# A change to a kernel

A Trainium2 kernel in raw Bass. Each change is traced through the code before it is run; then its result is given, and at the end why.

## The inputs

The reference program's inputs, by name, type and shape:

~~~text
L0_attn_x: float32 [8, 256, 128]
L0_attn_w_qkv: float32 [384, 128]
L0_attn_w_out: float32 [128, 128]
L0_ffn_router_w: float32 [128, 8]
L0_ffn_w_in: float32 [8, 128, 128]
L0_ffn_b_in: float32 [8, 128]
L0_ffn_w_out: float32 [8, 128, 128]
L0_ffn_b_out: float32 [8, 128]
~~~

## The kernel

This version passes the check below. Parts that the changes do not touch are left out, as marked.

~~~python
import concourse.bass as bass
from concourse import mybir
from contextlib import ExitStack
F32 = mybir.dt.float32
F32R = mybir.dt.float32r
BF16 = mybir.dt.bfloat16
ALU = mybir.AluOpType
ACT = mybir.ActivationFunctionType
X_AXIS = mybir.AxisListType.X
P = 128
B = 8
T = 256
E = 128
H = 16
D = E // H
NX = 8
PARTS = 3
PRODUCTS = ((0, 1), (0, 0), (0, 2), (1, 0), (1, 1), (2, 0))
ROWS = len(PRODUCTS) * D
KROWS = ROWS + PARTS
GB = 32
PAIRS = H // 2
QUADS = H // 4
TILES = B * T // P
CH = 512
CT = CH // P
NCH = B * T // CH
VW = 32
SCALE = 1.0 / float(D) ** 0.5
EPS = 1e-5
LOAD_WARM_UP = 8
WARM_UP = 30
MASKED = -(2.0 ** 100)
TWO_BF16_ONES = 1.0019378662109375
STACKS = 4
TURN_MAX, VALUES, S2, PV = 8, 12, 11, 15
COPY_O, TURN_O, TURN_ATTN, PROJECT_OUT, TURN_X1, LOGITS = 22, 23, 25, 26, 30, 31
PROJECT_QK = -14
LAST_S1, LAST_S2 = 8 * B - 1, 8 * B - 1 + S2
SCORE_JOBS = {0: (False, 0), 1: (True, 0), 2: (True, 2), 4: (False, 4), 5: (True, 4), 6: (True, 6)}
JOBS = 2 * len(SCORE_JOBS)
def batch_at(slot, offset):
    b, r = divmod(slot - offset, 8)
    return b if r == 0 and 0 <= b < B else None
def pair_at(slot):
    n = slot - S2
    return divmod(n, PAIRS) if 0 <= n < B * PAIRS else None
def quad_at(slot):
    n, r = divmod(slot - PV, 2)
    return divmod(n, QUADS) if r == 0 and 0 <= n < B * QUADS else None
def jobs_at(slot):
    b, r = divmod(slot, 8)
    if b >= B or r not in SCORE_JOBS:
        return None
    second, pair = SCORE_JOBS[r]
    return b, second, pair, b * JOBS + 2 * list(SCORE_JOBS).index(r)
def attention_moe(nc, x_t, x, wqkv_t, wout_t, router_w, w_in, b_in_t, w_out, b_out, out):
    scratch = nc.dram_tensor("scratch", [2, 2, ROWS, 2, PAIRS * T], BF16, kind="Internal").ap()
    with ExitStack() as ctx:
        def sb(name, shape, dt=F32):
            return ctx.enter_context(nc.sbuf_tensor(name, shape, dt))
        def sem(name):
            return ctx.enter_context(nc.semaphore(name))
        score_bank = [ctx.enter_context(nc.psum_tensor(f"score_bank{i}", [P, 512], F32)) for i in range(3)]
        st = ctx.enter_context(nc.psum_tensor("st", [P, 2, 512], F32))
        o_bank = ctx.enter_context(nc.psum_tensor("o_bank", [P, 512], F32))
        misc = [ctx.enter_context(nc.psum_tensor(f"misc{i}", [P, 512], F32)) for i in range(2)]
# ... lines 68 to 71 left out
        ident_bf = sb("ident_bf", [P, P], BF16)
# ... lines 73 to 88 left out
        x_t_sb = sb("x_t_sb", [P, B * T])
        x_sb = sb("x_rows", [P, TILES, E])
        parts = [sb(f"parts{i}", [P, PARTS, 2, T], BF16) for i in range(2)]
        qs = [sb(f"qs{i}", [P, PAIRS, T], BF16) for i in range(STACKS)]
        ks = [sb(f"ks{i}", [P, PAIRS, T], BF16) for i in range(STACKS)]
        v_sb = [sb(f"v{i}", [P, 2, H, VW]) for i in range(2)]
        max_parts = [sb(f"max_parts{i}", [P, 2, 2, PARTS, PAIRS]) for i in range(2)]
        max_t = sb("max_t", [2 * PARTS * PAIRS, T], BF16)
        probs = [sb(f"probs{g}", [P, 3, 4, P]) for g in range(QUADS)]
        o_t = sb("o_t", [P, 2, T])
        inv_sum = sb("inv_sum", [P, 2, H])
# ... lines 100 to 124 left out
        y_sb = sb("y_sb", [P, CT, E])
        qkv_w_loaded, out_w_loaded, moe_w_loaded = sem("qkv_w_loaded"), sem("out_w_loaded"), sem("moe_w_loaded")
        router_loaded = sem("router_loaded")
        first_stacked = [sem(f"first_stacked{i}") for i in range(2)]
        x_t_loaded = [sem(f"x_t_loaded{i}") for i in range(5)]
        x_loaded = [sem(f"x_loaded{i}") for i in range(B // 2)]
        base_ready, consts_ready, half_ready = sem("base_ready"), sem("consts_ready"), sem("half_ready")
        idle_zeroed, ones_ready = sem("idle_zeroed"), sem("ones_ready")
        v_zeroed, v_ones = sem("v_zeroed"), sem("v_ones")
        qk_projected, v_projected = sem("qk_projected"), sem("v_projected")
        part_top, part_rest, part_mid, part_low = sem("part_top"), sem("part_rest"), sem("part_mid"), sem("part_low")
        scratch_written = [sem(f"scratch_written{i}") for i in range(2)]
        stacked = [sem(f"stacked{i}") for i in range(STACKS)]
        max_stacked = [sem(f"max_stacked{i}") for i in range(STACKS)]
# ... lines 139 to 141 left out
        max_turned, max_copied = sem("max_turned"), sem("max_copied")
        st_ready, exp_done, masked, pv_done = sem("st_ready"), sem("exp_done"), sem("masked"), sem("pv_done")
# ... lines 144 to 161 left out
        EARLY, LATE = slice(0, TILES // 2), slice(TILES // 2, TILES)
        def upper_half(ap):
            return ap.bitcast(BF16)[:, :, :, :, 1::2]
        def stacks_in(b):
            return b // STACKS + (b % STACKS > 0)
        def projection_bank(b):
            return misc[1] if b == 1 else misc[0]
        @block.sync
        def _(sp):
            def copies(b, operand, part):
                places = [c for c, product in enumerate(PRODUCTS) if product[operand] == part]
                step = places[1] - places[0]
                at = scratch.offset + ((b % 2 * 2 + operand) * len(PRODUCTS) + places[0]) * E * T
                sp.dma_start(bass.AP(scratch.tensor, at, [[T, P], [step * E * T, len(places)], [1, T]]),
                             parts[b % 2][:, part, operand, :].unsqueeze(1).to_broadcast([P, len(places), T])).then_inc(scratch_written[b % 2], 16)
            def write_parts(b):
                if b >= 2:
                    if b == 2:
                        sp.wait_ge(first_stacked[0], 64)
                        sp.wait_ge(first_stacked[1], 64)
                    else:
                        sp.wait_ge(stacked[(b - 2) % STACKS], 64 * stacks_in(b - 2))
                sp.wait_ge(part_top, b + 1)
                copies(b, 0, 0)
                copies(b, 1, 0)
                sp.wait_ge(part_mid, b + 1)
                copies(b, 0, 1)
                copies(b, 1, 1)
                sp.wait_ge(part_low, b + 1)
                q_at, k_at = PRODUCTS.index((2, 0)), len(PRODUCTS) + PRODUCTS.index((0, 2))
                at = scratch.offset + (b % 2 * 2 * len(PRODUCTS) + q_at) * E * T
                sp.dma_start(bass.AP(scratch.tensor, at, [[T, P], [(k_at - q_at) * E * T, 2], [1, T]]),
                             parts[b % 2][:, 2, :, :]).then_inc(scratch_written[b % 2], 16)
            def stack_first_q(half):
                pairs = slice(half * PAIRS // 2, (half + 1) * PAIRS // 2)
                for r in range(2):
                    sp.dma_start(qs[0][64 * r:64 * r + ROWS, pairs, :],
                                 scratch[0, 0, :, r, :].rearrange("a (n t) -> a n t", n=PAIRS)[:, pairs, :]).then_inc(first_stacked[half], 16)
            def load_columns(i):
                cols = slice(2 * i * T, (2 * i + 2) * T)
                sp.dma_start(x_t_sb[:, cols], x_t[:, cols]).then_inc(x_t_loaded[1 + i], 16)
            def load_rows(i):
                tiles = slice(4 * i, 4 * i + 4)
                sp.dma_start(x_sb[:, tiles, :], x.rearrange("(n p) e -> p n e", p=P)[:, tiles, :]).then_inc(x_loaded[i], 16)
            def stack(b):
                sp.wait_ge(scratch_written[b % 2], 80 * (b // 2 + 1))
                if b >= STACKS:
                    sp.wait_ge(st_ready, PAIRS * (b - STACKS + 1))
                for i, operand in enumerate((qs, ks)):
                    for r in range(2):
                        sp.dma_start(operand[b % STACKS][64 * r:64 * r + ROWS, :, :],
                                     scratch[b % 2, i, :, r, :].rearrange("a (n t) -> a n t", n=PAIRS)).then_inc(stacked[b % STACKS], 16)
            def stack_max(b):
                sp.wait_ge(max_copied, b + 1)
                for r in range(2):
                    sp.dma_start(qs[b % STACKS][64 * r + ROWS:64 * r + KROWS, :, :],
                                 max_t[r * PARTS * PAIRS:(r + 1) * PARTS * PAIRS, :]).then_inc(max_stacked[b % STACKS], 16)
            sp.dma_start(wqkv_sb[:, :], wqkv_t).then_inc(qkv_w_loaded, 16)
            sp.dma_start(x_t_sb[:, 0:T], x_t[:, 0:T]).then_inc(x_t_loaded[0], 16)
            sp.dma_start(x_t_sb[:, T:2 * T], x_t[:, T:2 * T]).then_inc(x_t_loaded[1], 16)
            load_columns(1)
            sp.wait_ge(b_out_zeroed, 1)
            for i in range(PARTS):
                sp.dma_start(b_out_rows[i * GB:i * GB + PARTS * NX, :],
                             bass.AP(b_out.tensor, b_out.offset, [[0, PARTS], [E, NX], [1, E]])).then_inc(b_out_loaded, 16)
            write_parts(0)
            sp.wait_ge(ones_ready, 1)
            sp.wait_ge(scratch_written[0], 80)
            for half in range(2):
                stack_first_q(half)
            write_parts(1)
            sp.wait_ge(ones_ready, 2)
            stack(1)
            sp.wait_ge(ones_ready, STACKS)
            for slot in range(LAST_S1 + 2):
                b = batch_at(slot, TURN_MAX)
                if b is not None:
                    stack_max(b)
                b = batch_at(slot, PROJECT_QK + 2)
                if b is not None:
# ... lines 242 to 267 left out
        def _(pool):
# ... lines 269 to 299 left out
            def stack_b_out():
                pool.wait_ge(b_out_loaded, 16 * PARTS)
                pool.tensor_copy(b_out_part[:, :], b_out_rows[:, :]).then_inc(b_out_steps, 1)
                pool.wait_ge(b_out_steps, 1)
                pool.tensor_tensor(b_out_rest[:, :], b_out_rows[:, :], b_out_part[:, :], ALU.subtract).then_inc(b_out_steps, 1)
                pool.tensor_copy(b_out_stack[0:GB, :], b_out_rows[0:GB, :]).then_inc(b_out_steps, 1)
                pool.wait_ge(b_out_steps, 3)
                pool.tensor_copy(b_out_part[:, :], b_out_rest[:, :]).then_inc(b_out_steps, 1)
                pool.wait_ge(b_out_steps, 4)
                pool.tensor_copy(b_out_stack[GB:2 * GB, :], b_out_rest[GB:2 * GB, :]).then_inc(b_out_steps, 1)
                pool.wait_ge(b_out_steps, 5)
                pool.tensor_tensor(b_out_stack[2 * GB:3 * GB, :], b_out_rest[2 * GB:3 * GB, :], b_out_part[2 * GB:3 * GB, :],
                                   ALU.subtract).then_inc(b_out_steps, 1)
                pool.wait_ge(b_out_steps, 6)
            def split_gates(c):
                def block(a):
                    return gate_parts[:, :, :, a * NX:(a + 1) * NX]
                def thrice(ap):
                    return ap.unsqueeze(2).to_broadcast([P, CT, PARTS, NX])
# ... lines 319 to 329 left out
            def first_deviation(b):
                pool.wait_ge(moments_done, 2 * b + 2)
                if b:
                    pool.wait_ge(x1_done, 2 * b)
                pool.tensor_scalar(var_eps[:, :], moments[:, :, 1], EPS, None, ALU.add).then_inc(eps_added, 1)
                pool.wait_ge(eps_added, b + 1)
                pool.tensor_tensor(rstd[:, :], var_eps[:, :], half_power[:, 0:2], ALU.pow).then_inc(rstd_done, 1)
            def mask_probs(b, g):
                pool.wait_ge(exp_done, PAIRS * b + 2 * g + 2)
                own, other = probs[g][:, 0:3:2, :, :], probs[g][:, 1, :, :]
                pool.affine_select(out=own, in_=own, compare_op=ALU.is_ge, fill=0.0, base=0,
                                   pattern=[[0, 2], [0, 4], [1, P]], channel_multiplier=-1).then_inc(masked, 1)
                pool.affine_select(out=other, in_=other, compare_op=ALU.is_gt, fill=0.0, base=0,
                                   pattern=[[0, 4], [-1, P]], channel_multiplier=1).then_inc(masked, 1)
            stack_b_out()
            pool.wait_ge(half_ready, 1)
            for slot in range(LAST_S2 + 2):
                b = batch_at(slot, PROJECT_OUT + 1)
                if b is not None:
# ... lines 349 to 355 left out
            def second_deviation(c):
                for half in range(2):
                    two = slice(2 * half, 2 * half + 2)
                    pool.wait_ge(moments2_done, c * CT + 2 * half + 2)
                    pool.tensor_scalar(var2[:, two], moments2[:, two, 1], EPS, None, ALU.add).then_inc(eps2_added, 1)
                    pool.wait_ge(eps2_added, c * 2 + half + 1)
                    pool.tensor_tensor(rstd2[:, two], var2[:, two], half_power[:, two], ALU.pow).then_inc(rstd2_done, 1)
# ... lines 363 to 367 left out
        def _(act):
            def exponentials(b, p):
                g = p // 2
                if p % 2 == 0 and b:
                    act.wait_ge(pv_done, QUADS * (b - 1) + g + 1)
                act.wait_ge(st_ready, PAIRS * b + p + 1)
                two = slice(2 * (p % 2), 2 * (p % 2) + 2)
                nc.scalar.activation(probs[g][:, :, two, :].rearrange("p k j c -> p j k c"),
                                     st[:, :, 0:3 * P].rearrange("p j (k c) -> p j k c", k=3), ACT.Exp, scale=SCALE).then_inc(exp_done, 1)
            def take_top(b):
                act.wait_ge(qk_projected, b + 1)
                if b >= 2:
                    act.wait_ge(scratch_written[b % 2], 80 * (b // 2))
                nc.scalar.activation(parts[b % 2][:, 0, :, :], projection_bank(b)[:, :].rearrange("p (a t) -> p a t", a=2), ACT.Copy).then_inc(part_top, 1)
            def take_middle(b):
                act.wait_ge(part_rest, b + 1)
                nc.scalar.activation(parts[b % 2][:, 1, :, :], projection_bank(b)[:, :].rearrange("p (a t) -> p a t", a=2), ACT.Copy).then_inc(part_mid, 1)
            def copy_max(b):
                act.wait_ge(max_turned, b + 1)
                if b:
                    act.wait_ge(max_stacked[(b - 1) % STACKS], 32 * ((b - 1) // STACKS + 1))
                nc.scalar.activation(max_t[:, :], misc[0][0:2 * PARTS * PAIRS, :].bitcast(BF16)[:, 0:T], ACT.Copy).then_inc(max_copied, 1)
            def pad_v(b):
                act.wait_ge(v_projected, b + 1)
                if b >= 2:
                    act.wait_ge(pv_done, QUADS * (b - 1))
                else:
                    act.wait_ge(v_ones, 8)
                for kt in range(2):
                    for s in range(2):
                        dst = v_sb[b % 2][:, kt, :, (D + 1) * s:(D + 1) * s + D].rearrange("p (t s j) c -> p t s j c", t=2, s=2)[:, :, s, :, :]
                        src = misc[1][:, kt * E:(kt + 1) * E].rearrange("p (t s j c) -> p t s j c", t=2, s=2, j=4)[:, :, s, :, :]
                        nc.scalar.activation(dst, src, ACT.Copy).then_inc(v_padded, 1)
            def copy_output(b):
                act.wait_ge(pv_done, QUADS * (b + 1))
                if b:
                    act.wait_ge(o_turned, b)
                nc.scalar.activation(o_t[:, :, :], o_bank[:, :].rearrange("p (t q) -> p t q", t=2), ACT.Copy).then_inc(o_copied, 1)
            def copy_attention(b):
                act.wait_ge(attn_turned, b + 1)
                if b:
                    act.wait_ge(projected, b)
                nc.scalar.activation(attn_t[:, :], misc[0][:, 0:T], ACT.Copy).then_inc(attn_copied, 1)
            def copy_x1(b):
                act.wait_ge(x1_turned, b + 1)
                if b:
                    act.wait_ge(x1_lo_done, b)
                    act.wait_ge(logits_ready, b)
                nc.scalar.activation(x1_t[:, :], misc[0][:, 0:T], ACT.Copy).then_inc(x1_copied, 1)
            def copy_logits(b):
                act.wait_ge(logits_ready, b + 1)
                nc.scalar.activation(logits[:, 2 * b:2 * b + 2, :],
                                     misc[0][:, 0:2 * NX].rearrange("p (n e) -> p n e", n=2), ACT.Copy).then_inc(logits_copied, 1)
            def route_exponentials(tiles, k):
                act.wait_ge(route_shifted, k)
                nc.scalar.activation(route[1][:, tiles, :], route[0][:, tiles, :], ACT.Exp).then_inc(route_exp, 1)
            for b in range(2):
                take_top(b)
                take_middle(b)
            act.wait_ge(ones_ready, 1)
            act.wait_ge(scratch_written[0], 80)
            for half in range(2):
                for r in range(2):
                    pairs = slice(half * PAIRS // 2, (half + 1) * PAIRS // 2)
                    act.dma_start(ks[0][64 * r:64 * r + ROWS, pairs, :],
                                  scratch[0, 1, :, r, :].rearrange("a (n t) -> a n t", n=PAIRS)[:, pairs, :]).then_inc(first_stacked[half], 16)
            for slot in range(LAST_S2 + 1):
                n = pair_at(slot)
                if n is not None:
# ... lines 437 to 444 left out
            def gelu(c, e):
                n = c * NX + e
                act.wait_ge(hid_ready, n + 1)
                if n >= 2:
                    act.wait_ge(y_ready, n - 1)
                nc.scalar.activation(hid[e % 2][:, :], hid_bank[e % 2], ACT.Gelu_apprx_tanh,
                                     bias=b_in_sb[:, e:e + 1]).then_inc(gelu_done, 1)
            def copy_gates(c):
                act.wait_ge(gate_turned, c + 1)
                if c:
                    act.wait_ge(bias_ready, c)
                nc.scalar.activation(gate_t[:, :], gate_bank[0:PARTS * GB, :].bitcast(BF16)[:, 0:CH], ACT.Copy).then_inc(gate_copied, 1)
            def second_norm(c, n):
                if n == 0:
                    act.wait_ge(shift2_ready, c + 1)
                if n % 2 == 0 and c:
                    act.wait_ge(stored[n // 2], c * 16)
                nc.scalar.activation(y_sb[:, n, :], x1[:, c * CT + n, :], ACT.Identity, bias=shift2[:, n:n + 1], scale=rstd2[:, n:n + 1]).then_inc(y_normed, 1)
# ... lines 463 to 495 left out
        def _(dve):
            links = 0
            def link(ins, meanwhile=None):
                nonlocal links
                links += 1
                ins.then_inc(routing, 1)
                if meanwhile:
                    meanwhile()
                dve.wait_ge(routing, links)
            def route_shift(tiles, last):
                wide = row_stat[0][:, tiles].unsqueeze(2).to_broadcast([P, TILES // 2, NX])
                dve.wait_ge(logits_copied, last + 1)
                link(nc.vector.tensor_reduce(row_stat[0][:, tiles], logits[:, tiles, :], X_AXIS, ALU.max))
                nc.vector.tensor_tensor(route[0][:, tiles, :], logits[:, tiles, :], wide, ALU.subtract).then_inc(route_shifted, 1)
            def choose(tiles, k, stage, meanwhile=None):
                def wide(ap):
                    return ap[:, tiles].unsqueeze(2).to_broadcast([P, TILES // 2, NX])
                def first_largest(p, one_hot):
                    r4 = route[4][:, tiles, :]
                    link(nc.vector.tensor_reduce(row_stat[3][:, tiles], p, X_AXIS, ALU.max), meanwhile)
                    link(nc.vector.tensor_tensor(r4, p, wide(row_stat[3]), ALU.is_equal), meanwhile)
                    link(nc.vector.tensor_tensor(r4, r4, rank_w[:, tiles, :], ALU.mult), meanwhile)
                    link(nc.vector.tensor_reduce(row_stat[4][:, tiles], r4, X_AXIS, ALU.max), meanwhile)
                    link(nc.vector.tensor_tensor(one_hot, r4, wide(row_stat[4]), ALU.is_equal), meanwhile)
# ... lines 520 to 535 left out
            def take_low(b):
                p = parts[b % 2]
                dve.wait_ge(part_mid, b + 1)
                nc.vector.tensor_tensor(p[:, 2, :, :], projection_bank(b)[:, :].rearrange("p (a t) -> p a t", a=2), p[:, 1, :, :],
                                        ALU.subtract).then_inc(part_low, 1)
# ... lines 541 to 553 left out
            def split_max(b):
                part = max_parts[b % 2]
                upper = upper_half(part[:, :, :, :, :])
                dve.wait_ge(maxima, JOBS * (b + 1))
                nc.vector.tensor_tensor(part[:, :, :, 1, :], part[:, :, :, 0, :], upper[:, :, :, 0, :], ALU.subtract).then_inc(max_rested, 1)
                dve.wait_ge(max_rested, b + 1)
                nc.vector.tensor_tensor(part[:, :, :, 2, :], part[:, :, :, 1, :], upper[:, :, :, 1, :], ALU.subtract).then_inc(max_split, 1)
# ... lines 561 to 575 left out
            def first_residual(b):
                dve.wait_ge(projected, b + 1)
                dve.wait_ge(x_loaded[b // 2], 16)
                if b:
                    dve.wait_ge(x1_done, 2 * b)
                nc.vector.tensor_tensor(resid[:, :, :], misc[1][:, 0:T].rearrange("p (n e) -> p n e", n=2),
                                        x_sb[:, 2 * b:2 * b + 2, :], ALU.add).then_inc(resid_done, 1)
            def first_stats(b):
                dve.wait_ge(resid_done, b + 1)
                for n in range(2):
                    nc.vector.bn_stats(stats[:, n, :], resid[:, n, :]).then_inc(stats_done, 1)
            def first_moments(b):
                dve.wait_ge(stats_done, 2 * b + 2)
                for n in range(2):
                    nc.vector.bn_aggr(moments[:, n, :], stats[:, n, :]).then_inc(moments_done, 1)
            def first_norm(b):
                dve.wait_ge(rstd_done, b + 1)
                for n in range(2):
                    nc.vector.tensor_scalar(x1[:, 2 * b + n, :], resid[:, n, :], moments[:, n, 0:1], rstd[:, n:n + 1],
                                            ALU.subtract, ALU.mult).then_inc(x1_done, 1)
            def split_x1(b):
                cols = slice(b * T, (b + 1) * T)
                dve.wait_ge(x1_copied, b + 1)
                nc.vector.tensor_copy(x1_hi[:, cols], x1_t[:, :]).then_inc(x1_hi_done, 1)
                dve.wait_ge(x1_hi_done, b + 1)
                nc.vector.tensor_tensor(x1_lo[:, cols], x1_t[:, :], x1_hi[:, cols].bitcast(F32), ALU.subtract).then_inc(x1_lo_done, 1)
            def split_weights():
                dve.wait_ge(moe_w_loaded, 16 * 3)
                nc.vector.tensor_copy(w_in_hi[:, :, :], w_in_sb[:, :, :]).then_inc(w_hi_done, 1)
                dve.wait_ge(w_hi_done, 1)
                nc.vector.tensor_tensor(w_in_lo[:, :, :], w_in_sb[:, :, :], w_in_hi[:, :, :].bitcast(F32), ALU.subtract).then_inc(w_lo_done, 1)
            def ones_below(i):
                nc.vector.memset(ks[i][:, :, :].rearrange("p n t -> p (n t)").bitcast(F32), TWO_BF16_ONES).then_inc(ones_ready, 1)
            nc.vector.memset(idle_rows[:, :], 0.0).then_inc(idle_zeroed, 1)
            ones_below(0)
            ones_below(1)
            take_low(0)
            take_low(1)
            ones_below(2)
            ones_below(3)
            for slot in range(LAST_S2 + 1):
                b = batch_at(slot, TURN_O + 1)
                if b is not None:
# ... lines 619 to 647 left out
            def token_rows(c, n):
                return x1[:, c * CT + n, :]
            def add_share(c, e, n):
                nc.vector.scalar_tensor_tensor(token_rows(c, n), y_bank[e % 4][:, n * E:(n + 1) * E], gate[:, c * CT + n, e:e + 1],
                                               token_rows(c, n), ALU.mult, ALU.add).then_inc(y_added, 1)
            def add_tile(c, e, n):
                if n == 0:
                    dve.wait_ge(y_ready, c * NX + e + 1)
                if e == NX - 2:
                    if n == 0:
                        dve.wait_ge(bias_added, c + 1)
                elif e:
                    dve.wait_ge(y_added, c * (NX * CT) + (e - 1) * CT + n + 1)
                add_share(c, e, n)
            def add_expert(c, e):
                for n in range(CT):
                    add_tile(c, e, n)
# ... lines 665 to 675 left out
            def add_bias(c):
                dve.wait_ge(bias_ready, c + 1)
                dve.wait_ge(y_added, c * (NX * CT) + (NX - 2) * CT)
                rows = x1[:, c * CT:(c + 1) * CT, :]
                nc.vector.tensor_tensor(rows, bias_bank[:, :].rearrange("p (n e) -> p n e", n=CT), rows, ALU.add).then_inc(bias_added, 1)
            def second_stats(c, half):
                dve.wait_ge(y_added, c * (NX * CT) + (NX - 1) * CT + 2 * half + 2)
                for n in (2 * half, 2 * half + 1):
                    nc.vector.bn_stats(stats2[:, n, :], token_rows(c, n)).then_inc(stats2_done, 1)
            def second_moments(c, half):
                dve.wait_ge(stats2_done, c * CT + 2 * half + 2)
                for n in (2 * half, 2 * half + 1):
                    nc.vector.bn_aggr(moments2[:, n, :], stats2[:, n, :]).then_inc(moments2_done, 1)
            def second_norm(c, half):
                dve.wait_ge(rstd2_done, c * 2 + half + 1)
                dve.wait_ge(stored[half], c * 16)
                for n in (2 * half, 2 * half + 1):
                    nc.vector.tensor_scalar(y_sb[:, n, :], token_rows(c, n), moments2[:, n, 0:1], rstd2[:, n:n + 1],
                                            ALU.subtract, ALU.mult).then_inc(y_normed, 1)
            def second_shift(c):
                dve.wait_ge(rstd2_done, c * 2 + 2)
                nc.vector.scalar_tensor_tensor(shift2[:, :], moments2[:, :, 0], -1.0, rstd2[:, :], ALU.mult, ALU.mult).then_inc(shift2_ready, 1)
# ... lines 698 to 743 left out
        def _(pe):
            mm = nc.tensor.matmul
            def keep_warm(count):
                for _ in range(count):
                    mm(o_bank[:, :], idle_rows[:, 0:P], idle_rows[:, :], start=True, stop=True)
            def project_qk(b):
                bank = projection_bank(b)
                for a in range(2):
                    last = mm(bank[:, a * T:(a + 1) * T], wqkv_sb[:, a * E:(a + 1) * E], x_t_sb[:, b * T:(b + 1) * T],
                              start=a == 0, stop=a == 1, skip_group_check=True)
                last.then_inc(qk_projected, 1)
            def subtract_top(b):
                pe.wait_ge(part_top, b + 1)
                mm(projection_bank(b)[:, :], minus_bf[:, :], parts[b % 2][:, 0, :, :], start=False, stop=True, skip_group_check=True).then_inc(part_rest, 1)
            def project_v(b):
                if b == 1:
                    pe.wait_ge(v_padded, 4)
                elif b:
                    pe.wait_ge(resid_done, b - 1)
                for kt in range(2):
                    at = b * T + kt * P
                    last = mm(misc[1][:, kt * E:(kt + 1) * E], x_t_sb[:, at:at + P], wqkv_sb[:, 2 * E:3 * E], start=True, stop=True)
                last.then_inc(v_projected, 1)
            def scores(b, second, pair, job):
                q, k = qs[b % STACKS], ks[b % STACKS]
                heads, width = (2, 192) if second else (4, P)
                if b == 0 and job % (JOBS // 2) == 0:
                    pe.wait_ge(first_stacked[job // (JOBS // 2)], 64)
                if b and job % JOBS == 0:
                    pe.wait_ge(stacked[b % STACKS], 64 * stacks_in(b))
                for r in range(2):
                    if job + r >= 3:
                        pe.wait_ge(maxima, job + r - 2)
                    bank = score_bank[(job + r) % 3][:, 0:heads * width].rearrange("p (h c) -> p h c", h=heads)
                    rows = slice(64 * r, 64 * r + 64)
                    for half in range(2):
                        cols = slice(64 * half, 64 * half + 64)
                        if second:
                            at = bank[cols, :, :].rearrange("p h (a c) -> p h a c", a=3)[:, :, 0:3:2, :]
                            mask = edges[rows, 0:2, :].unsqueeze(1).to_broadcast([64, heads, 2, 64])
                        elif half:
                            at = bank[cols, :, 64:P]
                            mask = edges[rows, 1, :].unsqueeze(1).to_broadcast([64, heads, 64])
                        else:
                            at = bank[cols, :, :]
                            mask = edges[rows, 1:3, :].rearrange("p a c -> p (a c)").unsqueeze(1).to_broadcast([64, heads, P])
                        mm(at, ident_bf[rows, 64 * r:64 * r + 64], mask, start=True, stop=True)
                for i in range(heads):
                    for r in range(2):
                        rows = slice(64 * r, 64 * r + ROWS)
                        bank = score_bank[(job + r) % 3]
                        for half in range(2):
                            lo = 64 * half
                            if second:
                                keys, queries = slice(lo, lo + 192), slice(P + lo, P + lo + 64)
                            else:
                                keys, queries = slice(0, 64 + lo), slice(lo, lo + 64)
                            last = mm(bank[lo:lo + 64, i * width:i * width + keys.stop - keys.start], q[rows, pair + i, queries], k[rows, pair + i, keys],
                                      start=False, stop=True, skip_group_check=True)
                        if i == heads - 1:
                            last.then_inc(scores_ready, 1)
            def turned_scores(b, p):
                q, k = qs[b % STACKS], ks[b % STACKS]
                if p == 0:
                    pe.wait_ge(max_stacked[b % STACKS], 32 * (b // STACKS + 1))
                if b or p:
                    pe.wait_ge(exp_done, PAIRS * b + p)
                for kt in range(2):
                    for half in range(2):
                        for r in range(2):
                            rows, cols = slice(64 * r, 64 * r + KROWS), slice(64 * half, 64 * half + 64)
                            at = kt * P + 64 * half
                            last = mm(st[cols, r, kt * T:kt * P + T], k[rows, p, at:at + 64], q[rows, p, kt * P:T], start=True, stop=True)
                last.then_inc(st_ready, 1)
            def weigh_values(b, g):
                t, s = g // 2, g % 2
                pe.wait_ge(masked, 2 * (QUADS * b + g) + 2)
                if g == 0:
                    pe.wait_ge(v_padded, 4 * b + 4)
                    if b:
                        pe.wait_ge(o_copied, b)
                for kt in range(2):
                    for j in range(4):
                        v = v_sb[b % 2][:, kt, 4 * g + j, :]
                        rows = slice(VW * j, VW * (j + 1))
                        if kt == 0:
                            last = mm(o_bank[rows, t * T:(t + 1) * T], v, probs[g][:, 0:2, j, :], start=s == 0, stop=s == 1, skip_group_check=True)
                        else:
                            last = mm(o_bank[rows, t * T + P:(t + 1) * T], v, probs[g][:, 2, j, :], start=False, stop=s == 1, skip_group_check=True)
                last.then_inc(pv_done, 1)
            def turn_max(b):
                turned = misc[0][0:2 * PARTS * PAIRS, :].bitcast(BF16)
                if b >= 3:
                    pe.wait_ge(logits_copied, b - 2)
                elif b:
                    pe.wait_ge(part_low, b + 2)
                pe.wait_ge(max_split, b + 1)
                for n in range(2):
                    upper = upper_half(max_parts[b % 2][:, :, :, :, :])[:, n, :, :, :].rearrange("p r a n -> p (r a n)")
                    last = nc.tensor.transpose(turned[:, n * P:(n + 1) * P], upper, ident_bf[:, :])
                last.then_inc(max_turned, 1)
            def turn_output(b):
                if b + 1 < B:
                    pe.wait_ge(v_padded, 4 * b + 8)
                else:
                    pe.wait_ge(resid_done, b)
                pe.wait_ge(o_copied, b + 1)
                for n in range(2):
                    for t in range(2):
                        last = nc.tensor.transpose(misc[1][:, (2 * n + t) * P:(2 * n + t + 1) * P], o_t[:, t, n * P:(n + 1) * P], ident[:, :])
                last.then_inc(o_turned, 1)
            def turn_attention(b):
                if b + 2 < B:
                    pe.wait_ge(max_copied, b + 3)
                pe.wait_ge(normed, 4 * b + 4)
                for n in range(2):
                    last = nc.tensor.transpose(misc[0][:, n * P:(n + 1) * P], attn[:, n, :], ident[:, :])
                last.then_inc(attn_turned, 1)
            def project_out(b):
                pe.wait_ge(attn_copied, b + 1)
                for n in range(2):
                    last = mm(misc[1][:, n * E:(n + 1) * E], attn_t[:, n * P:(n + 1) * P], wout_sb[:, :], start=True, stop=True)
                last.then_inc(projected, 1)
            def turn_x1(b):
                if b + 5 < B:
                    pe.wait_ge(part_low, b + 6)
                pe.wait_ge(x1_done, 2 * b + 2)
                for n in range(2):
                    last = nc.tensor.transpose(misc[0][:, n * P:(n + 1) * P], x1[:, 2 * b + n, :], ident[:, :])
                last.then_inc(x1_turned, 1)
            def route_logits(b):
                pe.wait_ge(x1_copied, b + 1)
                for n in range(2):
                    last = mm(misc[0][:, n * NX:(n + 1) * NX], x1_t[:, n * P:(n + 1) * P], router_sb[:, :], start=True, stop=True)
                last.then_inc(logits_ready, 1)
            def first_layer(c, e):
                n = c * NX + e
                if n >= 2:
                    pe.wait_ge(gelu_done, n - 1)
                cols = slice(c * CH, (c + 1) * CH)
                for i, (w, xx) in enumerate(((w_in_lo, x1_hi), (w_in_hi, x1_lo), (w_in_hi, x1_hi))):
                    last = mm(hid_bank[e % 2], w[:, e, :], xx[:, cols], start=i == 0, stop=i == 2)
                last.then_inc(hid_ready, 1)
# ... lines 887 to 898 left out
            def turn_gates(c):
                pe.wait_ge(gate_split, c * 4 + 4)
                turned = gate_bank[0:PARTS * GB, :].bitcast(BF16)
                for n in range(CT):
                    last = nc.tensor.transpose(turned[:, n * P:(n + 1) * P], gate_parts[:, n, :, :].rearrange("p a g -> p (a g)"), ident_bf[:, :])
                last.then_inc(gate_turned, 1)
# ... lines 905 to 913 left out
            def unit(c, e):
                first_layer(c, e)
                second_layer(c, e - 1)
            pe.wait_ge(idle_zeroed, 1)
            keep_warm(LOAD_WARM_UP)
            pe.wait_ge(qkv_w_loaded, 16)
            pe.wait_ge(consts_ready, 1)
            for b in range(2):
                pe.wait_ge(x_t_loaded[b], 16)
                project_qk(b)
                subtract_top(b)
            pe.wait_ge(consts_ready, 7)
            keep_warm(WARM_UP)
            for slot in range(LAST_S2 + 1):
                n = pair_at(slot)
                if n is not None:
                    turned_scores(*n)
                elif slot < S2:
                    keep_warm(2)
                n = jobs_at(slot)
                if n is not None:
# ... lines 935 to 947 left out
                if b is not None:
                    if b % 2 == 0:
                        pe.wait_ge(x_t_loaded[1 + b // 2], 16)
                    if b == 2:
                        pe.wait_ge(part_low, 2)
                    elif b < 5:
                        pe.wait_ge(max_copied, b - 2)
                    else:
                        pe.wait_ge(attn_copied, b - 4)
# ... lines 957 to 1024 left out
_OUT = (B, T, E)
def kernel(L0_attn_x, L0_attn_w_qkv, L0_attn_w_out, L0_ffn_router_w, L0_ffn_w_in, L0_ffn_b_in, L0_ffn_w_out, L0_ffn_b_out):
# ... lines 1027 to 1049 left out
    args = [nc.dram_tensor(name, a.shape, F32, kind="ExternalInput").ap() for name, a in arrays.items()]
    args.append(nc.dram_tensor("out", (B * T, E), F32, kind="ExternalOutput").ap())
# ... lines 1052 to 1055 left out
~~~

## The check

Each version is built for the chip and then run in the instruction-level simulator with its race detector on. The run must end, and the outputs must be finite and agree with the reference within bounds. A version can fail by a data race, a semaphore race, a deadlock, NaN or inf, wrong values, a read of memory that it has not written, or a refusal by the build. The simulator fills memory that was never written with NaN and refuses most reads of bytes that still belong to an earlier tile.

## Change 1, to the kernel above

~~~diff
--- before.py
+++ after.py
@@ -29,10 +29,10 @@
 SCALE = 1.0 / float(D) ** 0.5
 EPS = 1e-5
 LOAD_WARM_UP = 8
-WARM_UP = 30
 MASKED = -(2.0 ** 100)
 TWO_BF16_ONES = 1.0019378662109375
 STACKS = 4
+PICKED = 4
 TURN_MAX, VALUES, S2, PV = 8, 12, 11, 15
 COPY_O, TURN_O, TURN_ATTN, PROJECT_OUT, TURN_X1, LOGITS = 22, 23, 25, 26, 30, 31
 PROJECT_QK = -14
@@ -89,11 +89,16 @@
         x_t_sb = sb("x_t_sb", [P, B * T])
         x_sb = sb("x_rows", [P, TILES, E])
         parts = [sb(f"parts{i}", [P, PARTS, 2, T], BF16) for i in range(2)]
-        qs = [sb(f"qs{i}", [P, PAIRS, T], BF16) for i in range(STACKS)]
-        ks = [sb(f"ks{i}", [P, PAIRS, T], BF16) for i in range(STACKS)]
+        stacks = [sb(f"stack{i}", [P, 2, PAIRS, T], BF16) for i in range(STACKS)]
+        qs = [stacks[i][:, 0, :, :] for i in range(STACKS)]
+        ks = [stacks[i][:, 1, :, :] for i in range(STACKS)]
+        pick = sb("pick", [P, 2, PARTS, PICKED, P], BF16)
+        pick_max = sb("pick_max", [P, PAIRS, 64], BF16)
+        max_places = sb("max_places", [P, PAIRS])
         v_sb = [sb(f"v{i}", [P, 2, H, VW]) for i in range(2)]
-        max_parts = [sb(f"max_parts{i}", [P, 2, 2, PARTS, PAIRS]) for i in range(2)]
-        max_t = sb("max_t", [2 * PARTS * PAIRS, T], BF16)
+        max_room = [sb(f"max_parts{i}", [P, 2, 2, 64]) for i in range(2)]
+        max_parts = [room[:, :, :, 0:PARTS * PAIRS].rearrange("p t r (a n) -> p t r a n", a=PARTS) for room in max_room]
+        max_t = [sb(f"max_t{i}", [P, T], BF16) for i in range(2)]
         probs = [sb(f"probs{g}", [P, 3, 4, P]) for g in range(QUADS)]
         o_t = sb("o_t", [P, 2, T])
         inv_sum = sb("inv_sum", [P, 2, H])
@@ -125,7 +130,10 @@
         y_sb = sb("y_sb", [P, CT, E])
         qkv_w_loaded, out_w_loaded, moe_w_loaded = sem("qkv_w_loaded"), sem("out_w_loaded"), sem("moe_w_loaded")
         router_loaded = sem("router_loaded")
-        first_stacked = [sem(f"first_stacked{i}") for i in range(2)]
+        first_stacked = sem("first_stacked")
+        pick_zeroed, picks_ready, max_picks = sem("pick_zeroed"), sem("picks_ready"), sem("max_picks")
+        picked, even_stacked, odd_stacked = sem("picked"), sem("even_stacked"), sem("odd_stacked")
+        ones_late, max_room_zeroed = sem("ones_late"), sem("max_room_zeroed")
         x_t_loaded = [sem(f"x_t_loaded{i}") for i in range(5)]
         x_loaded = [sem(f"x_loaded{i}") for i in range(B // 2)]
         base_ready, consts_ready, half_ready = sem("base_ready"), sem("consts_ready"), sem("half_ready")
@@ -162,6 +170,13 @@
         EARLY, LATE = slice(0, TILES // 2), slice(TILES // 2, TILES)
         def upper_half(ap):
             return ap.bitcast(BF16)[:, :, :, :, 1::2]
+        picked_columns = ident_bf[:, :].rearrange("p (d r n) -> p n r d", d=D, r=2)[:, 0:PICKED, :, :]
+        def pick_places(operand, part, a):
+            return pick[:, operand, part, :, :].rearrange("p n (r c) -> p n r c", r=2)[:, :, :, a * D:(a + 1) * D]
+        def picking_bank(n):
+            return (st[:, 0, :], st[:, 1, :], o_bank[:, :])[n % 3]
+        def max_stacks_in(b):
+            return b // STACKS + (b % STACKS > 0)
         def stacks_in(b):
             return b // STACKS + (b % STACKS > 0)
         def projection_bank(b):
@@ -177,8 +192,8 @@
             def write_parts(b):
                 if b >= 2:
                     if b == 2:
-                        sp.wait_ge(first_stacked[0], 64)
-                        sp.wait_ge(first_stacked[1], 64)
+                        sp.wait_ge(first_stacked, 64)
+                        sp.wait_ge(picked, PICKED)
                     else:
                         sp.wait_ge(stacked[(b - 2) % STACKS], 64 * stacks_in(b - 2))
                 sp.wait_ge(part_top, b + 1)
@@ -192,11 +207,12 @@
                 at = scratch.offset + (b % 2 * 2 * len(PRODUCTS) + q_at) * E * T
                 sp.dma_start(bass.AP(scratch.tensor, at, [[T, P], [(k_at - q_at) * E * T, 2], [1, T]]),
                              parts[b % 2][:, 2, :, :]).then_inc(scratch_written[b % 2], 16)
-            def stack_first_q(half):
-                pairs = slice(half * PAIRS // 2, (half + 1) * PAIRS // 2)
-                for r in range(2):
-                    sp.dma_start(qs[0][64 * r:64 * r + ROWS, pairs, :],
-                                 scratch[0, 0, :, r, :].rearrange("a (n t) -> a n t", n=PAIRS)[:, pairs, :]).then_inc(first_stacked[half], 16)
+            def stack_first():
+                pairs = slice(PICKED, PAIRS)
+                for i, operand in enumerate((qs, ks)):
+                    for r in range(2):
+                        sp.dma_start(operand[0][64 * r:64 * r + ROWS, pairs, :],
+                                     scratch[0, i, :, r, :].rearrange("a (n t) -> a n t", n=PAIRS)[:, pairs, :]).then_inc(first_stacked, 16)
             def load_columns(i):
                 cols = slice(2 * i * T, (2 * i + 2) * T)
                 sp.dma_start(x_t_sb[:, cols], x_t[:, cols]).then_inc(x_t_loaded[1 + i], 16)
@@ -215,7 +231,7 @@
                 sp.wait_ge(max_copied, b + 1)
                 for r in range(2):
                     sp.dma_start(qs[b % STACKS][64 * r + ROWS:64 * r + KROWS, :, :],
-                                 max_t[r * PARTS * PAIRS:(r + 1) * PARTS * PAIRS, :]).then_inc(max_stacked[b % STACKS], 16)
+                                 max_t[b % 2][64 * r:64 * r + PARTS * PAIRS, :]).then_inc(max_stacked[b % STACKS], 16)
             sp.dma_start(wqkv_sb[:, :], wqkv_t).then_inc(qkv_w_loaded, 16)
             sp.dma_start(x_t_sb[:, 0:T], x_t[:, 0:T]).then_inc(x_t_loaded[0], 16)
             sp.dma_start(x_t_sb[:, T:2 * T], x_t[:, T:2 * T]).then_inc(x_t_loaded[1], 16)
@@ -225,17 +241,16 @@
                 sp.dma_start(b_out_rows[i * GB:i * GB + PARTS * NX, :],
                              bass.AP(b_out.tensor, b_out.offset, [[0, PARTS], [E, NX], [1, E]])).then_inc(b_out_loaded, 16)
             write_parts(0)
+            write_parts(1)
             sp.wait_ge(ones_ready, 1)
             sp.wait_ge(scratch_written[0], 80)
-            for half in range(2):
-                stack_first_q(half)
-            write_parts(1)
+            stack_first()
             sp.wait_ge(ones_ready, 2)
             stack(1)
-            sp.wait_ge(ones_ready, STACKS)
+            sp.wait_ge(ones_late, 2)
             for slot in range(LAST_S1 + 2):
                 b = batch_at(slot, TURN_MAX)
-                if b is not None:
+                if b:
                     stack_max(b)
                 b = batch_at(slot, PROJECT_QK + 2)
                 if b is not None:
@@ -342,6 +357,8 @@
                 pool.affine_select(out=other, in_=other, compare_op=ALU.is_gt, fill=0.0, base=0,
                                    pattern=[[0, 4], [-1, P]], channel_multiplier=1).then_inc(masked, 1)
             stack_b_out()
+            for i in range(2, STACKS):
+                pool.memset(ks[i], 1.0).then_inc(ones_late, 1)
             pool.wait_ge(half_ready, 1)
             for slot in range(LAST_S2 + 2):
                 b = batch_at(slot, PROJECT_OUT + 1)
@@ -384,9 +401,11 @@
                 nc.scalar.activation(parts[b % 2][:, 1, :, :], projection_bank(b)[:, :].rearrange("p (a t) -> p a t", a=2), ACT.Copy).then_inc(part_mid, 1)
             def copy_max(b):
                 act.wait_ge(max_turned, b + 1)
-                if b:
-                    act.wait_ge(max_stacked[(b - 1) % STACKS], 32 * ((b - 1) // STACKS + 1))
-                nc.scalar.activation(max_t[:, :], misc[0][0:2 * PARTS * PAIRS, :].bitcast(BF16)[:, 0:T], ACT.Copy).then_inc(max_copied, 1)
+                if b == 2:
+                    act.wait_ge(st_ready, PAIRS)
+                elif b > 2:
+                    act.wait_ge(max_stacked[(b - 2) % STACKS], 32 * max_stacks_in(b - 2))
+                nc.scalar.activation(max_t[b % 2][:, :], misc[0][:, :].bitcast(BF16)[:, 0:T], ACT.Copy).then_inc(max_copied, 1)
             def pad_v(b):
                 act.wait_ge(v_projected, b + 1)
                 if b >= 2:
@@ -421,16 +440,21 @@
             def route_exponentials(tiles, k):
                 act.wait_ge(route_shifted, k)
                 nc.scalar.activation(route[1][:, tiles, :], route[0][:, tiles, :], ACT.Exp).then_inc(route_exp, 1)
+            def fill_picks():
+                act.wait_ge(pick_zeroed, 1)
+                act.wait_ge(consts_ready, 2)
+                for a, (part, _) in enumerate(PRODUCTS):
+                    nc.scalar.activation(pick_places(0, part, a), picked_columns, ACT.Copy).then_inc(picks_ready, 1)
+            def take_even(n):
+                act.wait_ge(picked, n + 1)
+                nc.scalar.activation(stacks[0][0:ROWS, :, n, :], picking_bank(n)[0:ROWS, :].rearrange("p (o t) -> p o t", o=2), ACT.Copy).then_inc(even_stacked, 1)
+            fill_picks()
             for b in range(2):
                 take_top(b)
                 take_middle(b)
             act.wait_ge(ones_ready, 1)
-            act.wait_ge(scratch_written[0], 80)
-            for half in range(2):
-                for r in range(2):
-                    pairs = slice(half * PAIRS // 2, (half + 1) * PAIRS // 2)
-                    act.dma_start(ks[0][64 * r:64 * r + ROWS, pairs, :],
-                                  scratch[0, 1, :, r, :].rearrange("a (n t) -> a n t", n=PAIRS)[:, pairs, :]).then_inc(first_stacked[half], 16)
+            for n in range(PICKED):
+                take_even(n)
             for slot in range(LAST_S2 + 1):
                 n = pair_at(slot)
                 if n is not None:
@@ -605,14 +629,33 @@
                 dve.wait_ge(w_hi_done, 1)
                 nc.vector.tensor_tensor(w_in_lo[:, :, :], w_in_sb[:, :, :], w_in_hi[:, :, :].bitcast(F32), ALU.subtract).then_inc(w_lo_done, 1)
             def ones_below(i):
-                nc.vector.memset(ks[i][:, :, :].rearrange("p n t -> p (n t)").bitcast(F32), TWO_BF16_ONES).then_inc(ones_ready, 1)
+                nc.vector.memset(ks[i].rearrange("p n t -> p (n t)").bitcast(F32), TWO_BF16_ONES).then_inc(ones_ready, 1)
+            def fill_picks():
+                dve.wait_ge(pick_zeroed, 1)
+                dve.wait_ge(consts_ready, 2)
+                for a, (_, part) in enumerate(PRODUCTS):
+                    nc.vector.tensor_copy(pick_places(1, part, a), picked_columns).then_inc(picks_ready, 1)
+                for r in range(2):
+                    lo = 64 * r
+                    places = ident_bf[64 * r:64 * r + 64, lo:lo + PARTS * PAIRS].rearrange("p (a n) -> p n a", a=PARTS)
+                    nc.vector.tensor_reduce(max_places[64 * r:64 * r + 64, :], places, X_AXIS, ALU.add).then_inc(max_picks, 1)
+                dve.wait_ge(max_picks, 2)
+                nc.vector.tensor_copy(pick_max[:, :, :], max_places[:, :].unsqueeze(2).to_broadcast([P, PAIRS, 64])).then_inc(max_picks, 1)
+            def take_odd(n):
+                dve.wait_ge(picked, n + 1)
+                nc.vector.tensor_copy(stacks[0][64:64 + ROWS, :, n, :], picking_bank(n)[64:64 + ROWS, :].rearrange("p (o t) -> p o t", o=2)).then_inc(odd_stacked, 1)
             nc.vector.memset(idle_rows[:, :], 0.0).then_inc(idle_zeroed, 1)
+            nc.vector.memset(pick[:, :, :, :, :].rearrange("p o a n c -> p (o a n c)").bitcast(F32), 0.0).then_inc(pick_zeroed, 1)
             ones_below(0)
             ones_below(1)
+            fill_picks()
+            for room in max_room:
+                nc.vector.memset(room[:, :, :, :], 0.0).then_inc(max_room_zeroed, 1)
+            dve.wait_ge(max_room_zeroed, 2)
             take_low(0)
             take_low(1)
-            ones_below(2)
-            ones_below(3)
+            for n in range(PICKED):
+                take_odd(n)
             for slot in range(LAST_S2 + 1):
                 b = batch_at(slot, TURN_O + 1)
                 if b is not None:
@@ -767,8 +810,11 @@
             def scores(b, second, pair, job):
                 q, k = qs[b % STACKS], ks[b % STACKS]
                 heads, width = (2, 192) if second else (4, P)
-                if b == 0 and job % (JOBS // 2) == 0:
-                    pe.wait_ge(first_stacked[job // (JOBS // 2)], 64)
+                if job == 0:
+                    pe.wait_ge(even_stacked, PICKED)
+                    pe.wait_ge(odd_stacked, PICKED)
+                if job == JOBS // 2:
+                    pe.wait_ge(first_stacked, 64)
                 if b and job % JOBS == 0:
                     pe.wait_ge(stacked[b % STACKS], 64 * stacks_in(b))
                 for r in range(2):
@@ -804,16 +850,25 @@
                             last.then_inc(scores_ready, 1)
             def turned_scores(b, p):
                 q, k = qs[b % STACKS], ks[b % STACKS]
-                if p == 0:
-                    pe.wait_ge(max_stacked[b % STACKS], 32 * (b // STACKS + 1))
+                if b == 0 and p == 0:
+                    pe.wait_ge(max_copied, 1)
+                    pe.wait_ge(max_picks, 3)
+                elif p == 0:
+                    pe.wait_ge(max_stacked[b % STACKS], 32 * max_stacks_in(b))
                 if b or p:
                     pe.wait_ge(exp_done, PAIRS * b + p)
                 for kt in range(2):
                     for half in range(2):
                         for r in range(2):
-                            rows, cols = slice(64 * r, 64 * r + KROWS), slice(64 * half, 64 * half + 64)
+                            rows, cols = slice(64 * r, 64 * r + (KROWS if b else ROWS)), slice(64 * half, 64 * half + 64)
                             at = kt * P + 64 * half
-                            last = mm(st[cols, r, kt * T:kt * P + T], k[rows, p, at:at + 64], q[rows, p, kt * P:T], start=True, stop=True)
+                            last = mm(st[cols, r, kt * T:kt * P + T], k[rows, p, at:at + 64], q[rows, p, kt * P:T], start=True, stop=b > 0)
+                for kt in range(2):
+                    for half in range(2):
+                        for r in range(2):
+                            if b == 0:
+                                rows, cols = slice(64 * r, 64 * r + 64), slice(64 * half, 64 * half + 64)
+                                last = mm(st[cols, r, kt * T:kt * P + T], pick_max[rows, p, :], max_t[0][rows, kt * P:T], start=False, stop=True, skip_group_check=True)
                 last.then_inc(st_ready, 1)
             def weigh_values(b, g):
                 t, s = g // 2, g % 2
@@ -831,15 +886,24 @@
                         else:
                             last = mm(o_bank[rows, t * T + P:(t + 1) * T], v, probs[g][:, 2, j, :], start=False, stop=s == 1, skip_group_check=True)
                 last.then_inc(pv_done, 1)
+            def pick_pair(n):
+                if n >= 3:
+                    pe.wait_ge(even_stacked, n - 2)
+                    pe.wait_ge(odd_stacked, n - 2)
+                for operand in range(2):
+                    for part in range(PARTS):
+                        last = mm(picking_bank(n)[:, operand * T:(operand + 1) * T], pick[:, operand, part, n, :], parts[0][:, part, operand, :],
+                                  start=operand + part == 0, stop=part == PARTS - 1, skip_group_check=True)
+                last.then_inc(picked, 1)
             def turn_max(b):
-                turned = misc[0][0:2 * PARTS * PAIRS, :].bitcast(BF16)
+                turned = misc[0][:, :].bitcast(BF16)
                 if b >= 3:
                     pe.wait_ge(logits_copied, b - 2)
                 elif b:
                     pe.wait_ge(part_low, b + 2)
                 pe.wait_ge(max_split, b + 1)
                 for n in range(2):
-                    upper = upper_half(max_parts[b % 2][:, :, :, :, :])[:, n, :, :, :].rearrange("p r a n -> p (r a n)")
+                    upper = max_room[b % 2][:, n, :, :].rearrange("p r c -> p (r c)").bitcast(BF16)[:, 1::2]
                     last = nc.tensor.transpose(turned[:, n * P:(n + 1) * P], upper, ident_bf[:, :])
                 last.then_inc(max_turned, 1)
             def turn_output(b):
@@ -922,8 +986,11 @@
                 pe.wait_ge(x_t_loaded[b], 16)
                 project_qk(b)
                 subtract_top(b)
+            pe.wait_ge(picks_ready, 2 * len(PRODUCTS))
+            pe.wait_ge(part_low, 1)
+            for n in range(PICKED):
+                pick_pair(n)
             pe.wait_ge(consts_ready, 7)
-            keep_warm(WARM_UP)
             for slot in range(LAST_S2 + 1):
                 n = pair_at(slot)
                 if n is not None:
~~~

### Trace

1. The hunks in order.
- Constants: `WARM_UP` goes, `PICKED = 4` comes.
- Buffers: `qs`/`ks` become views of `stacks[i]`. New are `pick`, `pick_max`, `max_places`, `max_room` (with `max_parts` as a view) and two `max_t` of 128 rows.
- Semaphores: `first_stacked` becomes one, and nine are added.
- Helpers: `picked_columns`, `pick_places`, `picking_bank` (st[:,0], st[:,1], o_bank), `max_stacks_in`.
- SP: waits of `write_parts(2)`, `stack_first`, `stack_max` source rows, `write_parts(1)` moved up, `ones_late`, `if b:`.
- Pool: memset of `ks[2]`, `ks[3]`.
- ACT: `copy_max`, `fill_picks`, `take_even`; its four DMAs of ks[0] are removed.
- DVE: `fill_picks`, `take_odd`, memsets; `ones_below(2)` and `(3)` removed.
- PE: waits in `scores`, a second pass in `turned_scores`, `pick_pair`, `turn_max` over 128 rows, `keep_warm(WARM_UP)` removed.

2. Does the pick select the right rows? Scratch row a*8+d of half r, pair n holds feature e = d*16 + r*8 + n. `"p (d r n) -> p n r d"` is the same split, and `pick_places` puts that one at column r*64 + a*8 + d. The matmul over `parts[0][:, part, operand, :]` therefore yields row 64r + 8a + d. Columns 48 to 63 of each half stay zero from the `pick` memset, which both fillers wait for with `pick_zeroed`. Whether `ident_bf` is ready at `consts_ready` 2 lies in lines left out. Twelve `picks_ready` increments meet `2 * len(PRODUCTS)` = 12.

3. Flags in `pick_pair`: start only at operand 0, part 0, which clears the whole bank's bits. Operand 1, part 0 then finds clear bits and overwrites columns 256:512, and later parts add. Correct.

4. Are the picked inputs complete? PE waits `part_low` 1. DVE raises it after waiting `part_mid` 1, which ACT raises after `take_top(0)`. All three parts are covered. ACT's `take_top(2)` rewrites parts[0] only after `qk_projected` 3, which PE issues after the picks, and matmuls complete in program order.

5. Bank reuse inside the picks: n = 0 uses st[:,0], 1 uses st[:,1], 2 uses o_bank, 3 uses st[:,0] again after `even_stacked` and `odd_stacked` reach 1. ACT reads rows 0:48 and DVE rows 64:112, different quadrants, so those two readers do not collide.

6. Who next writes each bank? st is next written by `turned_scores` at slot 11, after `scores` of slot 0 waited for both counts to reach 4. o_bank has another writer: `mm(o_bank[:, :], idle_rows[:, 0:P], idle_rows[:, :], start=True, stop=True)` in `keep_warm`. In the slot loop, slot 0 gives `pair_at(0)` = None and 0 < 11, so `elif slot < S2: keep_warm(2)` runs before `n = jobs_at(slot)`, hence before `pe.wait_ge(even_stacked, PICKED)`. Is anything before it a wait on the readers of o_bank?

7. PE's order is: `pick_pair(2)` writes o_bank and raises `picked` to 3; `pick_pair(3)` waits the two counts to reach 1 only; then `pe.wait_ge(consts_ready, 7)`; then two zero matmuls over all of o_bank. The readers are `take_even(2)` and `take_odd(2)`, which raise the counts to 3. PE has seen only 1 on each. Constants raise `consts_ready`, not these reads. So the PE write is unordered with ACT's and DVE's reads of the same bank and quadrants. The Trainium skill's PSUM page says the hardware neither arbitrates nor stalls a TensorE write against a ScalarE or VectorE read there; it raises a collision error and reads come back wrong. The missing edge is there whatever the timing, and the timing is close: takes 1 and 2 are still to run when take 0 releases `pick_pair(3)`.

8. Could pair 2 also be destroyed in value? If the zeros land first, q and k rows of pair 2 in batch 0 read as zero, a further consequence of the same race.

9. The second pass of `turned_scores` at b = 0. First pass: kt = 0 writes st[cols, r, 0:256] with start=True, then kt = 1 writes 256:384 of the same 2 KiB bank and quadrants with start=True. That clears the bits of columns 0:256, data kept. The max pass at kt = 0 has start=False, finds clear bits and overwrites the scores instead of adding. By the skill's rule on two groups in one bank, batch 0's first block would hold only the max term. That is a second fault, at slot 11 and later.

10. `pick_max`: `max_places` has 1 where row%64 = 8a+n; the copy waits `max_picks` 2, and PE waits 3. `max_t[0]` rows 24:64 are transposed zeros from `max_room`, zeroed before `take_low`. Finite everywhere, so no NaN from there.

11. Counts of the max path: `stack_max` skips b = 0. For b = 4, `max_stacks_in(4)` = 1, giving 32, and stack 0 then has 32; for b = 5 it is 2, giving 64. `copy_max(2)` waits `st_ready` 8, all readers of max_t[0]; `copy_max(3)` waits `max_stacked[1]` 32. These agree.

12. SP: `first_stacked` gets four DMAs, 64. Moving `write_parts(1)` up needs only `part_*` 2, from `take_top(1)`, `take_middle(1)` and `take_low(1)`, none of which waits on `stack_first`. `ones_late` 2 precedes stack(2) and stack(3). No cycle appears. Pool's memset writes only SBUF, which is legal. The DVE memset of ks[0] precedes `take_odd` through `picks_ready` and `picked`.

13. SBUF growth is about 9 KiB per partition (pick 6144, pick_max 1024, max_room 1280 more, max_t 512 more, places 32); the total cannot be formed from the printed lines.

14. Weighing: two faults stand. The slot 0 `keep_warm(2)` write of o_bank against the takes of pair 2 lacks any ordering on every schedule and is met first, before any score is computed. The cleared bits in st would come later, at slot 11. The forecast is a data race on o_bank.

Verdict before the run: it fails with a data race (chance of passing: 3 in 100).

### Result

The version failed with a data race.

~~~text
PsumBankConflict: PSUM bank conflict (core 0): PE WRITE(o_bank) and the earlier Activation READ(o_bank) both use PSUM bank 5, partitions 0-31, and nothing orders them: the earlier instruction is Activation instruction #13 and engine PE is only synchronized with Activation instructions through #11.
Prior Instruction I-524 : ACT Activation wait:S[picked]>=3 out=[dt.bfloat16@stack0_set+512:[[4096, 48], [2048, 2], [1, 256]]] in=[dt.float32@o_bank_set:[[512, 48], [1, 512]], 0, 1, 0] func=ActivationFunctionType.Copy  update:S[even_stacked]++1
Current Instruction I-1953 :  PE Matmult wait:S[consts_ready]>=7 out=[dt.float32@o_bank_set:[[512, 128], [1, 512]]] in=[dt.bfloat16@idle_rows_set:[[512, 128], [1, 512]], dt.bfloat16@idle_rows_set:[[512, 128], [1, 128]]] start_tensor_calc=True stop_tensor_calc=True tile_size=(128, 128) tile_position=(0, 0) 
~~~

## Trying a fix

Step 7 found it: Activation #13 is `take_even(2)`, the PE write is slot 0's `keep_warm(2)`, and #11 is `take_even(0)`. The waits for `PICKED` are to precede the slot loop. Step 9's cleared bits are mended too, with one start per st bank at b = 0.

~~~diff
--- before.py
+++ after.py
@@ -811,7 +811,4 @@
                 q, k = qs[b % STACKS], ks[b % STACKS]
                 heads, width = (2, 192) if second else (4, P)
-                if job == 0:
-                    pe.wait_ge(even_stacked, PICKED)
-                    pe.wait_ge(odd_stacked, PICKED)
                 if job == JOBS // 2:
                     pe.wait_ge(first_stacked, 64)
@@ -863,5 +860,5 @@
                             rows, cols = slice(64 * r, 64 * r + (KROWS if b else ROWS)), slice(64 * half, 64 * half + 64)
                             at = kt * P + 64 * half
-                            last = mm(st[cols, r, kt * T:kt * P + T], k[rows, p, at:at + 64], q[rows, p, kt * P:T], start=True, stop=b > 0)
+                            last = mm(st[cols, r, kt * T:kt * P + T], k[rows, p, at:at + 64], q[rows, p, kt * P:T], start=b > 0 or kt == 0, stop=b > 0, skip_group_check=True)
                 for kt in range(2):
                     for half in range(2):
@@ -991,4 +988,6 @@
             for n in range(PICKED):
                 pick_pair(n)
+            pe.wait_ge(even_stacked, PICKED)
+            pe.wait_ge(odd_stacked, PICKED)
             pe.wait_ge(consts_ready, 7)
             for slot in range(LAST_S2 + 1):
~~~

All eight takes now precede every later PE write, so o_bank and st are free. The takes need only `picked`, `ones_ready` and projection work already issued, so no cycle forms. At b = 0 the kt = 1 scores overwrite clear columns and leave the bits of 0:256 set, so the max terms add. The remaining risk is an ordering in left-out lines over misc[0], now used on 128 partitions, or a fault in the new max path. Chance of passing: 83 in 100.

The patched version passed the check.

The run confirms the two edits together; neither was tested alone, and the patched version was not run on a chip. The patch cures the race by moving both waits, and gives up only the overlap of slot 0's warm-up with the last takes. "The takes need only `picked`, `ones_ready` and projection work" is false: the ACT and DVE queues first pass `pick_zeroed` and `consts_ready` 2, and DVE's also `max_picks` 2 and `max_room_zeroed` 2. "With one start per st bank" is false too: for each pair of batch 0, each bank of `st` gets two starts at kt = 0, one for each half of 64 partitions. Those halves are different quadrants, so neither start clears the other's bits.

## Why change 1 failed

The Trainium skill's PSUM page gives both rules: PE must not write a bank and quadrant that ScalarE or VectorE is still reading, and a start clears the bits of the whole bank in the written quadrants. Before the change `o_bank` had no reader that early, and no product added to a block of `st` after a later start. A chip is exposed too: the hardware does not arbitrate, raises an error and returns wrong reads.

The trace in hindsight. The forecast was right. Steps 6 and 7 decided it, naming the bank, both engines, pair 2 and the known count of 1.

Step 1 is false in "nine are added": eight new names appear, and `first_stacked` already existed.

In step 7, "takes 1 and 2 are still to run" is a guess: PE needs both `even_stacked` 1 and `odd_stacked` 1, so ACT may be further on. That constants alone raise `consts_ready`, and step 2's `ident_bf`, rested on left-out lines; the result confirms the missing edge only.

Step 9's second fault was never run alone, but on a chip it follows from the rule on cleared bits. The patched version lacks it: `start=b > 0 or kt == 0` leaves the bits of columns 0:256 set, and 256:384 still overwrites on clear bits.

To carry over. When a PSUM bank gets a new reader on another engine, check that PE's next write to the bank and quadrants being read, a warm-up matmul's included, is ordered after every such read, not only after the reads that the last bank reuse waited for.
